# A change to a kernel

A Trainium2 kernel in raw Bass. Each change is traced through the code before it is run; then its result is given, and at the end why.

## The inputs

From the reference program:

~~~python
kernel_name = 'mk_adj_ffn_d1_adj_r2_10da6a'
_drawn_inputs = setup_inputs
def setup_inputs(seed: int=0):
    np.random.seed(seed)
    _w = jnp.asarray
    def _rec_inputs():
        import jax
        import jax.numpy as jnp
        _gk = jax.random.key(seed)
        x = -0.0002928 + 1 * jax.random.normal(jax.random.fold_in(_gk, 1), (128, 64, 128), jnp.float32)
        _a = jax.random.bernoulli(jax.random.fold_in(_gk, 2), 0.125, (64, 64))
        _a = jnp.logical_or(_a, jnp.swapaxes(_a, -1, -2))
        _a = jnp.logical_or(_a, jnp.eye(64, dtype=bool))
        adj = _a.astype(jnp.int32)
        return (x, adj)
    x, adj = _rec_inputs()
    def _L0_gnn_setup():
        import jax, jax.numpy as jnp
        import numpy as np
        ALPHA = 0.2
        key = jax.random.key(seed)
        k1, k2, k3, k4 = jax.random.split(key, 4)
        B, N, Din, Dout = (8, 1024, 128, 128)
        h = jax.random.normal(k1, (B, N, Din), dtype=jnp.float32)
        adj = jax.random.randint(k2, (N, N), 0, 2, dtype=jnp.int32)
        w_bound = float(np.sqrt(6.0 / (Din + Dout)))
        a_bound = float(np.sqrt(6.0 / (2 * Dout + 1)))
        W = jax.random.uniform(k3, (Din, Dout), dtype=jnp.float32, minval=-w_bound, maxval=w_bound)
        a = jax.random.uniform(k4, (2 * Dout, 1), dtype=jnp.float32, minval=-a_bound, maxval=a_bound)
        return {'h': h, 'adj': adj, 'W': W, 'a': a}
    _L0_gnn_all = _L0_gnn_setup()
    _L0_gnn_in = {k: v for k, v in _L0_gnn_all.items() if k in ('W', 'a')}
    del _L0_gnn_all
    def _L0_ffn_setup():
        import jax, jax.numpy as jnp
        import numpy as np
        B, S, D, H, E, K = (8, 4096, 128, 512, 8, 2)
        key = jax.random.key(seed)
        ks = jax.random.split(key, 7)
        s_in = 1.0 / np.sqrt(D)
        s_hid = 1.0 / np.sqrt(H)
        return {'x': jax.random.normal(ks[0], (B, S, D), dtype=jnp.float32), 'Wg': jax.random.uniform(ks[1], (E, D), jnp.float32, -s_in, s_in), 'bg': jax.random.uniform(ks[2], (E,), jnp.float32, -s_in, s_in), 'W1': jax.random.uniform(ks[3], (E, H, D), jnp.float32, -s_in, s_in), 'b1': jax.random.uniform(ks[4], (E, H), jnp.float32, -s_in, s_in), 'W2': jax.random.uniform(ks[5], (E, D, H), jnp.float32, -s_hid, s_hid), 'b2': jax.random.uniform(ks[6], (E, D), jnp.float32, -s_hid, s_hid)}
    _L0_ffn_all = _L0_ffn_setup()
    _L0_ffn_in = {k: v for k, v in _L0_ffn_all.items() if k in ('Wg', 'bg', 'W1', 'b1', 'W2', 'b2')}
    del _L0_ffn_all
    return {'x': x, 'adj': adj, 'L0_gnn_W': _L0_gnn_in['W'], 'L0_gnn_a': _L0_gnn_in['a'], 'L0_ffn_Wg': _L0_ffn_in['Wg'], 'L0_ffn_bg': _L0_ffn_in['bg'], 'L0_ffn_W1': _L0_ffn_in['W1'], 'L0_ffn_b1': _L0_ffn_in['b1'], 'L0_ffn_W2': _L0_ffn_in['W2'], 'L0_ffn_b2': _L0_ffn_in['b2']}
def setup_inputs(seed=0):
    import zlib
    import numpy as np
    out = dict(_drawn_inputs(seed))
    spreads = {}
    factors = {'L0_ffn_b1': 4.006, 'L0_ffn_b2': 3.186}
    for name, (base, spread) in spreads.items():
        noise = np.random.default_rng([zlib.crc32(name.encode()), seed]).standard_normal(out[name].shape)
        drawn = base * np.exp(spread * noise) if base else spread * noise
        out[name] = jnp.asarray(drawn.astype(out[name].dtype))
    for name, factor in factors.items():
        out[name] = (out[name] * factor).astype(out[name].dtype)
    return out
~~~

## The kernel

This version passes the check below. Parts that the changes do not touch are left out, as marked.

~~~python
import concourse.bass as bass
from concourse import mybir
from contextlib import ExitStack
F32 = mybir.dt.float32
F32R = mybir.dt.float32r
BF16 = mybir.dt.bfloat16
I32 = mybir.dt.int32
U32 = mybir.dt.uint32
ALU = mybir.AluOpType
ACT = mybir.ActivationFunctionType
AX = mybir.AxisListType.X
P = 128
NODES = 64
TOKENS = 128 * NODES
D = 128
H = 512
E = 8
SUB = 4
GROUP = SUB * P
GROUPS = TOKENS // GROUP
HC = H // P
WEIGHT, ID = D, D + 1
ROW = D + 2
CAP = TOKENS + GROUP
EPS = 1e-5
SLOPE = 0.2
BATCHES = [slice(0, 1), slice(1, 4), slice(4, 8), slice(8, 12), slice(12, GROUPS)]
BATCH = 4
FULL = TOKENS // GROUP
BUFS = 4
QUADS = 7
POOL_SUMS = 4
EARLY_SUMS = 6
STAGES = 5
MASKED = -1e30
META = 4
FIRST = 1
C_IDENT = 0
C_BEFORE = C_IDENT + P
C_EXPERT = C_BEFORE + P
C_BASE = C_EXPERT + 2 * SUB * E
C_TOKEN = C_BASE + SUB * E
C_PAD = C_TOKEN + 2 * SUB
C_FULL = C_PAD + SUB
C_END = C_FULL + FULL
def shape_constants(np):
    c = np.zeros((P, C_END), np.float32)
    c[:, C_IDENT:C_IDENT + P] = np.eye(P)
    c[:, C_BEFORE:C_BEFORE + P] = np.triu(np.ones((P, P)), 1)
    c[:, C_EXPERT:C_BASE] = np.tile(np.arange(E), 2 * SUB)
    c[:, C_BASE:C_TOKEN] = np.tile(np.arange(E) * CAP, SUB)
    for k in range(2):
        c[:, C_TOKEN + k * SUB:C_TOKEN + (k + 1) * SUB] = (np.arange(P)[:, None] * SUB + np.arange(SUB)[None, :]
                                                           + k * TOKENS - GROUP)
    c[:, C_PAD:C_FULL] = 2 * TOKENS + np.arange(P)[:, None] * SUB + np.arange(SUB)[None, :]
    c[:, C_FULL:C_END] = GROUP * (np.arange(FULL) + 1)
    return c
def gnn_moe_kernel(nc, x, adj, w, wt, a, wg_t, bg, w1_t, b1_t, w2_t, b2_t, consts, out):
    ctx = ExitStack()
    with ctx:
        def sb(name, shape, dt=F32):
            return ctx.enter_context(nc.sbuf_tensor(name, shape, dt))
        def sem(name):
            return ctx.enter_context(nc.semaphore(name))
        slots = nc.dram_tensor("expert_slots", [E * CAP, ROW], F32, kind="Internal").ap()
        moe_rows = nc.dram_tensor("moe_rows", [2 * TOKENS + GROUP, D], F32, kind="Internal").ap()
# ... lines 67 to 72 left out
        ident_b = sb("ident_b", [P, P], BF16)
        before_b = sb("before_b", [P, P], BF16)
        ones_b = sb("ones_b", [P, P], BF16)
        minus_half = sb("minus_half", [P, BATCH, SUB])
        act_scratch = sb("act_scratch", [P, 1])
        pool_scratch = sb("pool_scratch", [P, 1])
        w_sb = sb("w_sb", [P, D])
# ... lines 80 to 84 left out
        mask_b = sb("mask_b", [P, SUB, P], BF16)
# ... lines 86 to 95 left out
        pad_rows = sb("pad_rows", [P, SUB, ROW])
# ... lines 97 to 99 left out
        var1 = sb("var1", [P, GROUPS, SUB])
        rstd1 = sb("rstd1", [P, GROUPS, SUB])
        bn2 = sb("bn2", [P, SUB, 6])
        mv2 = sb("mv2", [P, SUB, 2])
        var2 = sb("var2", [P, SUB])
        rstd2 = sb("rstd2", [P, SUB])
        shift = sb("shift", [P, SUB])
        xn1 = sb("xn1", [P, SUB, D])
        xn1_t = sb("xn1_t", [P, GROUP])
        z = sb("z", [P, SUB, P])
        wh = sb("wh", [P, SUB, D])
# ... lines 111 to 140 left out
        count_i = sb("count_i", [P, E], I32)
# ... lines 142 to 147 left out
        until_i = sb("until_i", [P, E + 2], I32)
# ... lines 149 to 164 left out
        def moe_in(k, g):
            free = E if k == 0 else E - 1
            home = ((w1_raw, w2_raw), (w1_hi, w1_lo, w2_hi))[k][g // free][:, g % free]
            return home.bitcast(F32) if len(home.shape) == 2 else home.bitcast(F32).rearrange("p c d -> p (c d)")
        bank = [ctx.enter_context(nc.psum_tensor(f"bank{n}", [P, 512], F32)) for n in range(8)]
        ps_t1, ps_z, ps_wh, ps_tp, ps_av, ps_t3, ps_route, ps_setup = bank
        ps_gate, ps_rank, ps_count = ps_route[:, 0:SUB * E], ps_setup[:, 0:SUB * E], ps_setup[:, 64:64 + E]
        ps_h = bank[0:4]
        ps_x, ps_y, ps_yt = bank[4:7]
        c_w = sem("c_w")
        c_wt = sem("c_wt")
# ... lines 176 to 192 left out
        pads_ok = sem("pads_ok")
# ... lines 194 to 199 left out
        var1_ok = sem("var1_ok")
        var2_ok = sem("var2_ok")
        rstd1_ok = sem("rstd1_ok")
        rstd2_ok = sem("rstd2_ok")
        shift_ok = sem("shift_ok")
        xn1_ok = sem("xn1_ok")
        xn1_ps = sem("xn1_ps")
# ... lines 207 to 209 left out
        z_ok = sem("z_ok")
# ... lines 211 to 224 left out
        xn2_ok = sem("xn2_ok")
        xn2_ps = sem("xn2_ps")
        xn2_t_ok = sem("xn2_t_ok")
        gate_ps = sem("gate_ps")
        logit_ok = sem("logit_ok")
# ... lines 230 to 255 left out
        table_ok = sem("table_ok")
        pads_out = sem("pads_out")
        pad0_out = sem("pad0_out")
# ... lines 259 to 279 left out
        scattered = [sem(f"scattered{b}") for b in range(BUFS)]
        def tiles(ap):
            return ap[:, :].rearrange("p (t j) -> p t j", t=SUB)
        def later(n):
            return not isinstance(n, int) or n > 0
        def by_steps(eng, step):
            def at(t):
                step(t, [t - n if 0 <= t - n < GROUPS else None for n in range(STAGES)], t % 2, t // 2)
            for t in range(6):
                at(t)
            with eng.Fori(3, GROUPS // 2) as m:
                for q in range(2):
                    step(2 * m + q, [2 * m + (q - n) for n in range(STAGES)], q, m)
            for t in range(GROUPS, GROUPS + STAGES - 1):
                at(t)
        def block_bounds(eng):
            eng.wait_ge(table_ok, 1)
            return [0] + [eng.value_load(until_i[0:1, e:e + 1], min_val=1, max_val=TOKENS * 2 // GROUP + E)
                          for e in range(E)]
        def pairs_and_rest(eng):
            eng.wait_ge(table_ok, 1)
            return [eng.value_load(until_i[0:1, E + n:E + n + 1], min_val=1, max_val=most) for n, most in ((0, E), (1, 2))]
        def all_sent(eng, pairs, rest):
            for b in range(2):
                eng.wait_ge(scattered[b], pairs * (16 * SUB) + 16 * SUB * QUADS)
            eng.wait_ge(scattered[2], rest * (16 * SUB) + 16 * SUB * QUADS)
            eng.wait_ge(scattered[3], 16 * SUB * (QUADS + 1))
        block = ctx.enter_context(nc.Block())
        @block.sync
        def _(sp):
# ... lines 310 to 329 left out
            def pass_on(m, q):
                g = 2 * m + q
                xn2_due, sent, passed = [v if isinstance(v, int) else nc.snap(v) for v in
                                         (SUB * g + SUB, 16 * 2 * SUB * m, 32 * g)]
                sp.wait_ge(xn2_ok, xn2_due)
                if later(m):
                    sp.wait_ge(rows_out[q], sent)
                if later(g):
                    sp.wait_ge(rowx_ok, passed)
                for k in range(2):
                    sp.dma_start(rows[q][:, k, :, 0:D], xn2[q][:, :, :]).then_inc(rowx_ok, 16)
            for q in range(2):
                pass_on(0, q)
            with sp.Fori(1, GROUPS // 2) as m:
                for q in range(2):
                    pass_on(m, q)
            sp.wait_ge(pads_ok, 1)
            sp.wait_ge(table_ok, 1)
            n = sp.value_load(count_i[0:1, 0:1], min_val=0, max_val=TOKENS)
            sp.dma_start(slots[bass.ds(n, GROUP), :].rearrange("(p s) r -> p s r", s=SUB), pad_rows[:, :, :]).then_inc(pad0_out, 16)
            bounds = block_bounds(sp)
            sp.wait_ge(pad0_out, 16)
            def load_block(first_row, i):
                sp.wait_ge(xs_ps, i + FIRST)
                sp.wait_ge(meta_ok, i + FIRST)
                sp.dma_start(xs[:, :, :], slots[bass.ds(first_row, GROUP), :].rearrange("(p s) r -> p s r", s=SUB)
                             ).then_inc(xs_in, 16)
            with sp.Fori(0, bounds[1]) as i:
                own = nc.s_assert_within(i, 0, FULL - 1, skip_runtime_bounds_check_because="an expert has at most TOKENS tokens")
                for q in range(2):
                    due = sp.value_load(due_i[0:1, bass.ds(own, 1), q], min_val=16 * 2 * SUB, max_val=16 * 2 * SUB * (GROUPS // 2))
                    sp.wait_ge(rows_out[q], due)
                    sp.sem_inc(due_met, 1)
                load_block(own * GROUP, i)
            sp.wait_ge(pads_out, 16 * (E - 1))
            for q in range(2):
                sp.wait_ge(rows_out[q], 16 * 2 * SUB * (GROUPS // 2))
            for e in range(1, E):
                with sp.Fori(bounds[e], bounds[e + 1]) as i:
                    row = nc.s_assert_within((i - bounds[e]) * GROUP + e * CAP, e * CAP, (e + 1) * CAP - GROUP,
                                             skip_runtime_bounds_check_because="an expert has at most TOKENS tokens")
                    load_block(row, i)
            sp.wait_ge(xs_in, bounds[E] * 16)
            sp.sem_inc(xs_in, 16)
            def read_plane(k, g):
                sp.dma_start(moe_in(k, g), moe_groups[k, g]).then_inc((moe_got, moe_got1)[k][g], 16)
            sp.wait_ge(landed, bounds[E - 1])
            sp.sem_inc(due_met, 1)
            for g in range(GROUPS):
# ... lines 379 to 388 left out
        @block.gpsimd
        def _(pool):
            nc.gpsimd.memset(adj_i[:, :], 0).then_inc(int_zeros, 1)
            nc.gpsimd.memset(minus_half[:, :, :], -0.5)
            nc.gpsimd.memset(pad_rows[:, :, :], 0.0).then_inc(row_zeros, 1)
            pool.wait_ge(c_cst, 16)
            pool.wait_ge(row_zeros, 1)
            nc.gpsimd.tensor_copy(pad_rows[:, :, ID].bitcast(I32), cst[:, C_PAD:C_FULL]).then_inc(pads_ok, 1)
            def first_rstd(b):
                n = BATCHES[b].stop - BATCHES[b].start
                pool.wait_ge(var1_ok, b + 1)
                nc.gpsimd.tensor_tensor(rstd1[:, BATCHES[b], :], var1[:, BATCHES[b], :], minus_half[:, 0:n, :], ALU.pow
                                        ).then_inc(rstd1_ok, 1)
            def step(t, groups, q, m):
                _, _, gx, _, gr = groups
                if isinstance(t, int) and t == 0:
                    first_rstd(0)
                if gx is not None:
                    pool.wait_ge(var2_ok, gx + 1)
                    if later(gx):
                        pool.wait_ge(xn2_ok, SUB * gx)
                    nc.gpsimd.tensor_tensor(rstd2[:, :], var2[:, :], minus_half[:, 0, :], ALU.pow).then_inc(rstd2_ok, 1)
                if isinstance(t, int) and t + 1 < len(BATCHES):
                    first_rstd(t + 1)
                if gr is not None:
                    pool.wait_ge(slot_ok, gr + 1)
                    pool.wait_ge(rowx_ok, 32 * (gr + 1))
                    pool.sem_inc(stood, 1)
                    for k in range(2):
                        for j in range(SUB):
                            nc.gpsimd.indirect_dma_start(
                                out=slots, out_offset=bass.IndirectOffsetOnAxis(
                                    ap=slot_i[q][:, k * SUB + j:k * SUB + j + 1], axis=0),
                                in_=rows[q][:, k, j, :], in_offset=None).then_inc(rows_out[q], 16)
            by_steps(pool, step)
            pairs, rest = pairs_and_rest(pool)
            def send_rows(i, b):
                pool.wait_ge(ys_ok, i + (FIRST + 2))
                pool.sem_inc(stood, 1)
                for t in range(SUB):
                    nc.gpsimd.indirect_dma_start(
                        out=moe_rows, out_offset=bass.IndirectOffsetOnAxis(ap=ysi[b][:, t:t + 1], axis=0),
                        in_=ys[b][:, t, :], in_offset=None).then_inc(scattered[b], 16)
            def land(b, sent):
                pool.wait_ge(scattered[b], sent * (16 * SUB))
                pool.sem_inc(landed, 1)
            def pool_sum(g):
                pool.wait_ge(moe_got[g], 16)
                x2 = x_all[:, g, :, :].rearrange("p s d -> p (s d)")
                nc.gpsimd.tensor_tensor(x2, x2, moe_in(0, g), ALU.add).then_inc(pool_sum_ok, 1)
# ... lines 439 to 456 left out
                pool_sum(g)
        @block.scalar
        def _(act):
            act.wait_ge(c_cst, 16)
            nc.scalar.copy(act_scratch[:, :], cst[:, 0:1]).then_inc(yb_ok, FIRST)
            def high_halves(e):
                act.wait_ge(c_w1, 16)
                act.wait_ge(c_w2, 16)
                nc.scalar.copy(w1_hi[:, bass.ds(e, 1), :].rearrange("p e h -> p (e h)"),
                               w1_raw[:, bass.ds(e, 1), :].rearrange("p e h -> p (e h)"))
                nc.scalar.copy(w2_hi[:, bass.ds(e, 1), :, :].rearrange("p e c d -> p (e c d)"),
                               w2_raw[:, bass.ds(e, 1), :, :].rearrange("p e c d -> p (e c d)")).then_inc(hi_ok, 1)
            act.wait_ge(wa_ps, 1)
            nc.scalar.copy(w_a[:, :, :], ps_setup[:, 0:2 * P].rearrange("p (k j) -> p k j", k=2)).then_inc(wa_ok, 1)
            def step(t, groups, q, m):
                g0, g1, gx, gl, _ = groups
                if g1 is not None:
                    act.wait_ge(neg_ok, g1 + 1)
                    if later(g1):
                        act.wait_ge(prob_ps, g1)
                    for j in range(SUB):
                        nc.scalar.activation(prob[:, j, :], score[:, j, :], ACT.Exp, bias=neg_max[:, j:j + 1],
                                             accum_out=psum_row[:, j:j + 1]).then_inc(exp_ok, 1)
                if g1 is not None:
                    act.wait_ge(prob_ps, g1 + 1)
                    if later(g1):
                        act.wait_ge(av_ps, g1)
                    nc.scalar.copy(prob_t[:, :, :], tiles(ps_tp)).then_inc(prob_t_ok, 1)
                if g0 is not None:
                    act.wait_ge(xn1_ps, g0 + 1)
                    if later(g0):
                        act.wait_ge(wh_ps, g0)
                    nc.scalar.copy(xn1_t[:, :], ps_t1[:, :]).then_inc(xn1_t_ok, 1)
                if gl is not None:
                    act.wait_ge(gap_ok, gl + 1)
                    nc.scalar.activation(gap_e[:, :], gap[:, :], ACT.Exp).then_inc(gape_ok, 1)
                if g1 is not None:
                    act.wait_ge(av_ps, g1 + 1)
                    act.wait_ge(inv_ok, g1 + 1)
                    if later(g1):
                        act.wait_ge(xr_ok, g1)
                        act.wait_ge(u_ok, g1)
                    for j in range(SUB):
                        last = nc.scalar.activation(hrelu[:, j, :], tiles(ps_av)[:, j, :], ACT.Relu, scale=inv_sum[:, j:j + 1])
                    last.then_inc(hrelu_ok, 1)
                    for j in range(SUB):
                        last = nc.scalar.activation(hexp[:, j, :], tiles(ps_av)[:, j, :], ACT.Exp, scale=inv_sum[:, j:j + 1])
                    last.then_inc(hexp_ok, 1)
                if g0 is not None:
                    act.wait_ge(z_ps, g0 + 1)
                    if later(g0):
                        act.wait_ge(score_ok, g0)
                    nc.scalar.copy(z[:, :, :], tiles(ps_z)).then_inc(z_ok, 1)
                if gx is not None:
                    act.wait_ge(shift_ok, gx + 1)
                    if later(gx - 1):
                        act.wait_ge(rowx_ok, 32 * (gx - 1))
                    for j in range(SUB):
                        nc.scalar.activation(xn2[q][:, j, :], x_all[:, bass.ds(gx, 1), j, :].rearrange("p g d -> p (g d)"), ACT.Identity, bias=shift[:, j:j + 1],
                                             scale=rstd2[:, j:j + 1]).then_inc(xn2_ok, 1)
                if gx is not None:
                    act.wait_ge(xn2_ps, gx + 1)
                    if later(gx):
                        act.wait_ge(gate_ps, gx)
                    nc.scalar.copy(xn2_t[:, :], ps_t3[:, :]).then_inc(xn2_t_ok, 1)
                if g0 is not None:
                    act.wait_ge(wh_ps, g0 + 1)
                    nc.scalar.copy(wh[:, :, :], tiles(ps_wh)).then_inc(wh_ok, 1)
                if not isinstance(t, int) and q == 0:
                    high_halves(m - 3)
                if isinstance(t, int) and GROUPS <= t < GROUPS + 3:
                    high_halves(t - GROUPS + 5)
            by_steps(act, step)
            bounds = block_bounds(act)
            act.wait_ge(c_b1, 16)
            act.wait_ge(c_b2, 16)
            def round_x(i):
                act.wait_ge(xs_ps, i + FIRST + 1)
                nc.scalar.copy(xh[:, :], ps_x[:, :]).then_inc(xh_ok, 1)
            round_x(0)
            act.wait_ge(pads_ok, 1)
            for e in range(1, E):
                n = act.value_load(count_i[0:1, e:e + 1], min_val=0, max_val=TOKENS)
                act.dma_start(slots[bass.ds(n + e * CAP, GROUP), :].rearrange("(p s) r -> p s r", s=SUB),
                              pad_rows[:, :, :]).then_inc(pads_out, 16)
            for e in range(E):
                with act.Fori(bounds[e], bounds[e + 1]) as i:
                    for c in range(HC):
                        act.wait_ge(h_ps, HC * i + (c + 1))
                        nc.scalar.activation(hr[c], ps_h[c][:, :], ACT.Relu, bias=b1_sb[:, e, c:c + 1]
# ... lines 547 to 559 left out
        def _(dve):
# ... lines 561 to 581 left out
            def first_stats(b):
                for g in range(BATCHES[b].start, BATCHES[b].stop):
                    dve.wait_ge(x_in[g % 2], 16 * (g // 2 + 1))
                    for j in range(SUB):
                        last = nc.vector.bn_stats(bn1[:, g - BATCHES[b].start, j, :], x_all[:, g, j, :])
                last.then_inc(stats1_ok, 1)
                dve.wait_ge(stats1_ok, b + 1)
                for g in range(BATCHES[b].start, BATCHES[b].stop):
                    for j in range(SUB):
                        last = nc.vector.bn_aggr(mv1[:, g, j, :], bn1[:, g - BATCHES[b].start, j, :])
                last.then_inc(aggr1_ok, 1)
                dve.wait_ge(aggr1_ok, b + 1)
                nc.vector.tensor_scalar(var1[:, BATCHES[b], :], mv1[:, BATCHES[b], :, 1], EPS, None, ALU.add).then_inc(var1_ok, 1)
            def step(t, groups, q, m):
                g0, g1, gx, gl, gr = groups
                if isinstance(t, int) and t == 0:
                    first_stats(0)
                if gr is not None:
                    dve.wait_ge(rank_ps, gr + 1)
                    dve.wait_ge(base_ok, gr + 1)
                    nc.vector.tensor_tensor(rank[:, :, :], ps_rank.rearrange("p (t e) -> p t e", t=SUB),
                                            base[:, :, :], ALU.add).then_inc(rank_ok, 1)
                    nc.vector.tensor_tensor(count_f[:, bass.ds(gr + 1, 1), :].rearrange("p g e -> p (g e)"), ps_count,
                                            count_f[:, bass.ds(gr, 1), :].rearrange("p g e -> p (g e)"), ALU.add
# ... lines 606 to 653 left out
                if gl is not None:
                    if later(gl):
                        dve.wait_ge(rowid_ok, gl)
                        dve.wait_ge(token_ok, gl)
                    nc.vector.tensor_scalar(token_f[:, :, :], token_f[:, :, :], float(GROUP), None, ALU.add).then_inc(token_ok, 1)
                if gx is not None:
                    for j in range(SUB):
                        last = nc.vector.bn_aggr(mv2[:, j, :], bn2[:, j, :])
                    last.then_inc(aggr2_ok, 1)
                if gx is not None:
                    dve.wait_ge(aggr2_ok, gx + 1)
                    nc.vector.tensor_scalar(var2[:, :], mv2[:, :, 1], EPS, None, ALU.add).then_inc(var2_ok, 1)
                if g0 is not None:
                    if not later(t - 6):
                        dve.wait_ge(rstd1_ok, 1 + sum(g0 >= batch.start for batch in BATCHES[1:]))
                    if later(g0):
                        dve.wait_ge(xn1_ps, g0)
# ... lines 671 to 709 left out
                    nc.vector.tensor_tensor(chosen_b[:, :, :], chosen[:, 0, :, :], chosen[:, 1, :, :], ALU.add
                                            ).then_inc(chosenb_ok, 1)
                if gx is not None:
                    dve.wait_ge(rstd2_ok, gx + 1)
                    if later(gx):
                        dve.wait_ge(xn2_ok, SUB * gx)
                    nc.vector.scalar_tensor_tensor(shift[:, :], mv2[:, :, 0], -1.0, rstd2[:, :], ALU.mult, ALU.mult
                                                   ).then_inc(shift_ok, 1)
                if gl is not None:
                    dve.wait_ge(gape_ok, gl + 1)
                    nc.vector.tensor_scalar(gap_1[:, :], gap_e[:, :], 1.0, None, ALU.add).then_inc(gap1_ok, 1)
                if gl is not None:
                    if later(m + (q - 2)):
                        dve.wait_ge(rows_out[1 - q], 16 * 2 * SUB * (m + (q - 2)))
                    dve.wait_ge(gap1_ok, gl + 1)
                    nc.vector.reciprocal(rows[1 - q][:, 0, :, WEIGHT], gap_1[:, :]).then_inc(p1_ok, 1)
                    dve.wait_ge(p1_ok, gl + 1)
                    nc.vector.tensor_tensor(rows[1 - q][:, 1, :, WEIGHT], gap_e[:, :], rows[1 - q][:, 0, :, WEIGHT], ALU.mult
                                            ).then_inc(p2_ok, 1)
                    dve.wait_ge(token_ok, gl + 1)
                    dve.wait_ge(above_ok, gl + 1)
                    nc.vector.scalar_tensor_tensor(rows[1 - q][:, 0, :, ID].bitcast(I32), above[:, :], float(TOKENS), token_f[:, 0, :],
                                                   ALU.mult, ALU.add)
                    nc.vector.scalar_tensor_tensor(rows[1 - q][:, 1, :, ID].bitcast(I32), above[:, :], -float(TOKENS), token_f[:, 1, :],
                                                   ALU.mult, ALU.add).then_inc(rowid_ok, 1)
                if isinstance(t, int) and t + 1 < len(BATCHES):
                    first_stats(t + 1)
                if not isinstance(t, int) and q == 1:
                    low_halves(m - 3)
                if isinstance(t, int) and GROUPS < t < GROUPS + 4:
                    low_halves(t - GROUPS + 4)
            def low_halves(e):
                dve.wait_ge(hi_ok, e + 1)
                for lo, raw, hi in ((w1_lo[:, bass.ds(e, 1), :], w1_raw[:, bass.ds(e, 1), :], w1_hi[:, bass.ds(e, 1), :]),
                                    (w2_lo[:, bass.ds(e, 1), :, :], w2_raw[:, bass.ds(e, 1), :, :],
                                     w2_hi[:, bass.ds(e, 1), :, :])):
                    flat = "p e h -> p (e h)" if raw is not None and len(raw.shape) == 3 else "p e c d -> p (e c d)"
                    last = nc.vector.tensor_tensor(lo.rearrange(flat), raw.rearrange(flat), hi.rearrange(flat).bitcast(F32),
                                                   ALU.subtract)
                last.then_inc(lo_ok, 1)
# ... lines 750 to 782 left out
            def low_x(i):
                dve.wait_ge(xh_ok, i + 1)
                nc.vector.tensor_tensor(xl[:, :], ps_x[:, :], xh[:, :].bitcast(F32), ALU.subtract).then_inc(xl_ok, 1)
            def keep_meta(i):
                dve.wait_ge(xs_in, 16 * (i + 1))
                nc.vector.tensor_copy(meta[:, bass.ds(i & (META - 1), 1), :, :].rearrange("p n t k -> p (n t) k"),
                                      xs[:, :, WEIGHT:ROW]).then_inc(meta_ok, 1)
            def weigh(i, b, sent):
                kept = (i + META) & (META - 1)
                dve.wait_ge(meta_ok, i + FIRST + 1)
                dve.wait_ge(yt_ps, i + 2)
                if later(sent):
                    dve.wait_ge(scattered[b], sent * (16 * SUB))
                nc.vector.tensor_tensor(ys[b][:, :, :], tiles(ps_yt), meta[:, bass.ds(kept, 1), :, 0].rearrange("p n t -> p (n t)")
                                        [:, :, None].to_broadcast([P, SUB, D]), ALU.mult)
                nc.vector.tensor_copy(ysi[b][:, :], meta[:, bass.ds(kept, 1), :, 1].rearrange("p n t -> p (n t)").bitcast(I32)
                                      ).then_inc(ys_ok, 1)
# ... lines 800 to 814 left out
            def turn(i, b, sent):
                halve_hidden(i + 1)
                weigh(i, b, sent)
# ... lines 818 to 839 left out
            def low_sum(g):
                dve.wait_ge(moe_got[g], 16)
                x2 = x_all[:, g, :, :].rearrange("p s d -> p (s d)")
                nc.vector.tensor_tensor(x2, x2, moe_in(0, g), ALU.add).then_inc(sum_ok, 1)
# ... lines 844 to 848 left out
            for g in range(GROUPS):
# ... lines 850 to 854 left out
                x2 = x_all[:, g, :, :].rearrange("p s d -> p (s d)")
                nc.vector.tensor_tensor(x2, x2, moe_in(1, g), ALU.add).then_inc(final_ok, 1)
        @block.tensor
        def _(pe):
            pe.wait_ge(c_cst, 16)
            pe.wait_ge(c_wt, 16)
            pe.wait_ge(a_rep_ok, 1)
            nc.tensor.matmul(ps_setup[:, 0:P], wt_sb[:, :], a_rep[:, 0, :], start=True, stop=True).then_inc(xs_ps, FIRST)
            nc.tensor.matmul(ps_setup[:, P:2 * P], wt_sb[:, :], a_rep[:, 1, :], start=True, stop=True).then_inc(wa_ps, 1)
            def step(t, groups, q, m):
                g0, g1, gx, gl, _ = groups
                if g1 is not None:
                    if later(g1):
                        pe.wait_ge(prob_t_ok, g1)
                    for j in range(SUB):
                        pe.wait_ge(exp_ok, SUB * g1 + (j + 1))
                        last = nc.tensor.transpose(tiles(ps_tp)[:, j, :], prob[:, j, :], ident)
                    last.then_inc(prob_ps, 1)
# ... lines 873 to 909 left out
                                                start=False, stop=j == SUB - 1)
                    last.then_inc(z_ps, 1)
                if gx is not None:
                    if later(gx):
                        pe.wait_ge(xn2_t_ok, gx)
                    for j in range(SUB):
                        pe.wait_ge(xn2_ok, SUB * gx + (j + 1))
                        last = nc.tensor.transpose(tiles(ps_t3)[:, j, :], xn2[q][:, j, :], ident)
                    last.then_inc(xn2_ps, 1)
# ... lines 919 to 935 left out
                                                start=True, stop=True)
                    last.then_inc(gate_ps, 1)
            by_steps(pe, step)
            bounds = block_bounds(pe)
            def transpose_x(i):
                pe.wait_ge(xs_in, 16 * (i + 1))
                for t in range(SUB):
                    last = nc.tensor.transpose(ps_x[:, t * P:(t + 1) * P], xs[:, t, 0:D], ident)
                last.then_inc(xs_ps, 1)
            def transpose_y(i):
                pe.wait_ge(yb_ok, i + (FIRST + 1))
                pe.wait_ge(ys_ok, i + (1 + FIRST))
                for t in range(SUB):
                    last = nc.tensor.transpose(ps_yt[:, t * D:(t + 1) * D], yb[:, t * P:(t + 1) * P], ident)
                last.then_inc(yt_ps, 1)
# ... lines 951 to 976 left out
def kernel(x, adj, L0_gnn_W, L0_gnn_a, L0_ffn_Wg, L0_ffn_bg, L0_ffn_W1, L0_ffn_b1, L0_ffn_W2, L0_ffn_b2):
# ... lines 978 to 980 left out
    def laid(v):
        return np.ascontiguousarray(v)
# ... lines 983 to 998 left out
    aps = {n: nc.dram_tensor(n, v.shape, mybir.dt.from_np(v.dtype), kind="ExternalInput").ap() for n, v in arrays.items()}
    out = nc.dram_tensor("out", (TOKENS, D), F32, kind="ExternalOutput").ap()
# ... lines 1001 to 1004 left out
~~~

## The check

Each version is built for the chip and then run in the instruction-level simulator with its race detector on. The run must end, and the outputs must be finite and agree with the reference within bounds. A version can fail by a data race, a semaphore race, a deadlock, NaN or inf, wrong values, a read of memory that it has not written, or a refusal by the build. The simulator fills memory that was never written with NaN and refuses most reads of bytes that still belong to an earlier tile.

## Change 1, to the kernel above

~~~diff
--- before.py
+++ after.py
@@ -30,6 +30,7 @@
 BUFS = 4
 QUADS = 7
 POOL_SUMS = 4
+FILL_STEP, FILL_NORM, FILL_TABLE = 4, 10, 28
 EARLY_SUMS = 6
 STAGES = 5
 MASKED = -1e30
@@ -73,7 +74,9 @@
         ident_b = sb("ident_b", [P, P], BF16)
         before_b = sb("before_b", [P, P], BF16)
         ones_b = sb("ones_b", [P, P], BF16)
-        minus_half = sb("minus_half", [P, BATCH, SUB])
+        log_v = sb("log_v", [P, BATCH, SUB])
+        root = sb("root", [P, BATCH, SUB])
+        square = sb("square", [P, BATCH, SUB])
         act_scratch = sb("act_scratch", [P, 1])
         pool_scratch = sb("pool_scratch", [P, 1])
         w_sb = sb("w_sb", [P, D])
@@ -104,6 +107,9 @@
         var2 = sb("var2", [P, SUB])
         rstd2 = sb("rstd2", [P, SUB])
         shift = sb("shift", [P, SUB])
+        log2_v = sb("log2_v", [P, SUB])
+        root2 = sb("root2", [P, SUB])
+        square2 = sb("square2", [P, SUB])
         xn1 = sb("xn1", [P, SUB, D])
         xn1_t = sb("xn1_t", [P, GROUP])
         z = sb("z", [P, SUB, P])
@@ -169,6 +175,7 @@
         bank = [ctx.enter_context(nc.psum_tensor(f"bank{n}", [P, 512], F32)) for n in range(8)]
         ps_t1, ps_z, ps_wh, ps_tp, ps_av, ps_t3, ps_route, ps_setup = bank
         ps_gate, ps_rank, ps_count = ps_route[:, 0:SUB * E], ps_setup[:, 0:SUB * E], ps_setup[:, 64:64 + E]
+        ps_fill = ps_route[:, P:SUB * P]
         ps_h = bank[0:4]
         ps_x, ps_y, ps_yt = bank[4:7]
         c_w = sem("c_w")
@@ -200,6 +207,12 @@
         var1_ok = sem("var1_ok")
         var2_ok = sem("var2_ok")
         rstd1_ok = sem("rstd1_ok")
+        log1_ok = sem("log1_ok")
+        root1_ok = sem("root1_ok")
+        square1_ok = sem("square1_ok")
+        log2_ok = sem("log2_ok")
+        root2_ok = sem("root2_ok")
+        square2_ok = sem("square2_ok")
         rstd2_ok = sem("rstd2_ok")
         shift_ok = sem("shift_ok")
         xn1_ok = sem("xn1_ok")
@@ -285,17 +298,18 @@
         def by_steps(eng, step):
             def at(t):
                 step(t, [t - n if 0 <= t - n < GROUPS else None for n in range(STAGES)], t % 2, t // 2)
-            for t in range(6):
+            for t in range(E):
                 at(t)
-            with eng.Fori(3, GROUPS // 2) as m:
+            with eng.Fori(E // 2, GROUPS // 2) as m:
                 for q in range(2):
                     step(2 * m + q, [2 * m + (q - n) for n in range(STAGES)], q, m)
             for t in range(GROUPS, GROUPS + STAGES - 1):
                 at(t)
+        def block_bound(eng, e):
+            return eng.value_load(until_i[0:1, e:e + 1], min_val=1, max_val=TOKENS * 2 // GROUP + E)
         def block_bounds(eng):
             eng.wait_ge(table_ok, 1)
-            return [0] + [eng.value_load(until_i[0:1, e:e + 1], min_val=1, max_val=TOKENS * 2 // GROUP + E)
-                          for e in range(E)]
+            return [0] + [block_bound(eng, e) for e in range(E)]
         def pairs_and_rest(eng):
             eng.wait_ge(table_ok, 1)
             return [eng.value_load(until_i[0:1, E + n:E + n + 1], min_val=1, max_val=most) for n, most in ((0, E), (1, 2))]
@@ -347,24 +361,25 @@
             sp.wait_ge(table_ok, 1)
             n = sp.value_load(count_i[0:1, 0:1], min_val=0, max_val=TOKENS)
             sp.dma_start(slots[bass.ds(n, GROUP), :].rearrange("(p s) r -> p s r", s=SUB), pad_rows[:, :, :]).then_inc(pad0_out, 16)
-            bounds = block_bounds(sp)
-            sp.wait_ge(pad0_out, 16)
             def load_block(first_row, i):
                 sp.wait_ge(xs_ps, i + FIRST)
                 sp.wait_ge(meta_ok, i + FIRST)
                 sp.dma_start(xs[:, :, :], slots[bass.ds(first_row, GROUP), :].rearrange("(p s) r -> p s r", s=SUB)
                              ).then_inc(xs_in, 16)
+            bounds = [0, block_bound(sp, 0)]
             with sp.Fori(0, bounds[1]) as i:
                 own = nc.s_assert_within(i, 0, FULL - 1, skip_runtime_bounds_check_because="an expert has at most TOKENS tokens")
                 for q in range(2):
                     due = sp.value_load(due_i[0:1, bass.ds(own, 1), q], min_val=16 * 2 * SUB, max_val=16 * 2 * SUB * (GROUPS // 2))
                     sp.wait_ge(rows_out[q], due)
                     sp.sem_inc(due_met, 1)
+                sp.wait_ge(pad0_out, 16)
                 load_block(own * GROUP, i)
-            sp.wait_ge(pads_out, 16 * (E - 1))
             for q in range(2):
                 sp.wait_ge(rows_out[q], 16 * 2 * SUB * (GROUPS // 2))
             for e in range(1, E):
+                bounds.append(block_bound(sp, e))
+                sp.wait_ge(pads_out, 16 * e)
                 with sp.Fori(bounds[e], bounds[e + 1]) as i:
                     row = nc.s_assert_within((i - bounds[e]) * GROUP + e * CAP, e * CAP, (e + 1) * CAP - GROUP,
                                              skip_runtime_bounds_check_because="an expert has at most TOKENS tokens")
@@ -389,27 +404,12 @@
         @block.gpsimd
         def _(pool):
             nc.gpsimd.memset(adj_i[:, :], 0).then_inc(int_zeros, 1)
-            nc.gpsimd.memset(minus_half[:, :, :], -0.5)
             nc.gpsimd.memset(pad_rows[:, :, :], 0.0).then_inc(row_zeros, 1)
             pool.wait_ge(c_cst, 16)
             pool.wait_ge(row_zeros, 1)
             nc.gpsimd.tensor_copy(pad_rows[:, :, ID].bitcast(I32), cst[:, C_PAD:C_FULL]).then_inc(pads_ok, 1)
-            def first_rstd(b):
-                n = BATCHES[b].stop - BATCHES[b].start
-                pool.wait_ge(var1_ok, b + 1)
-                nc.gpsimd.tensor_tensor(rstd1[:, BATCHES[b], :], var1[:, BATCHES[b], :], minus_half[:, 0:n, :], ALU.pow
-                                        ).then_inc(rstd1_ok, 1)
             def step(t, groups, q, m):
-                _, _, gx, _, gr = groups
-                if isinstance(t, int) and t == 0:
-                    first_rstd(0)
-                if gx is not None:
-                    pool.wait_ge(var2_ok, gx + 1)
-                    if later(gx):
-                        pool.wait_ge(xn2_ok, SUB * gx)
-                    nc.gpsimd.tensor_tensor(rstd2[:, :], var2[:, :], minus_half[:, 0, :], ALU.pow).then_inc(rstd2_ok, 1)
-                if isinstance(t, int) and t + 1 < len(BATCHES):
-                    first_rstd(t + 1)
+                gr = groups[4]
                 if gr is not None:
                     pool.wait_ge(slot_ok, gr + 1)
                     pool.wait_ge(rowx_ok, 32 * (gr + 1))
@@ -457,6 +457,7 @@
                 pool_sum(g)
         @block.scalar
         def _(act):
+            nc.scalar.preload_act_table_set("natural_log_exp_and_others")
             act.wait_ge(c_cst, 16)
             nc.scalar.copy(act_scratch[:, :], cst[:, 0:1]).then_inc(yb_ok, FIRST)
             def high_halves(e):
@@ -468,8 +469,18 @@
                                w2_raw[:, bass.ds(e, 1), :, :].rearrange("p e c d -> p (e c d)")).then_inc(hi_ok, 1)
             act.wait_ge(wa_ps, 1)
             nc.scalar.copy(w_a[:, :, :], ps_setup[:, 0:2 * P].rearrange("p (k j) -> p k j", k=2)).then_inc(wa_ok, 1)
+            def first_root(b):
+                n = BATCHES[b].stop - BATCHES[b].start
+                act.wait_ge(var1_ok, b + 1)
+                if b > 0:
+                    act.wait_ge(rstd1_ok, b)
+                nc.scalar.activation(log_v[:, 0:n, :], var1[:, BATCHES[b], :], ACT.Ln).then_inc(log1_ok, 1)
+                act.wait_ge(log1_ok, b + 1)
+                nc.scalar.activation(root[:, 0:n, :], log_v[:, 0:n, :], ACT.Exp, scale=-0.5).then_inc(root1_ok, 1)
             def step(t, groups, q, m):
                 g0, g1, gx, gl, _ = groups
+                if isinstance(t, int) and t == 0:
+                    first_root(0)
                 if g1 is not None:
                     act.wait_ge(neg_ok, g1 + 1)
                     if later(g1):
@@ -490,6 +501,11 @@
                 if gl is not None:
                     act.wait_ge(gap_ok, gl + 1)
                     nc.scalar.activation(gap_e[:, :], gap[:, :], ACT.Exp).then_inc(gape_ok, 1)
+                if gx is not None:
+                    act.wait_ge(var2_ok, gx + 1)
+                    nc.scalar.activation(log2_v[:, :], var2[:, :], ACT.Ln).then_inc(log2_ok, 1)
+                    act.wait_ge(log2_ok, gx + 1)
+                    nc.scalar.activation(root2[:, :], log2_v[:, :], ACT.Exp, scale=-0.5).then_inc(root2_ok, 1)
                 if g1 is not None:
                     act.wait_ge(av_ps, g1 + 1)
                     act.wait_ge(inv_ok, g1 + 1)
@@ -522,24 +538,26 @@
                 if g0 is not None:
                     act.wait_ge(wh_ps, g0 + 1)
                     nc.scalar.copy(wh[:, :, :], tiles(ps_wh)).then_inc(wh_ok, 1)
-                if not isinstance(t, int) and q == 0:
-                    high_halves(m - 3)
-                if isinstance(t, int) and GROUPS <= t < GROUPS + 3:
-                    high_halves(t - GROUPS + 5)
+                if isinstance(t, int) and t + 1 < len(BATCHES):
+                    first_root(t + 1)
+                if not isinstance(t, int):
+                    high_halves(2 * m + (q - E))
             by_steps(act, step)
-            bounds = block_bounds(act)
+            act.wait_ge(table_ok, 1)
+            act.wait_ge(pads_ok, 1)
             act.wait_ge(c_b1, 16)
             act.wait_ge(c_b2, 16)
             def round_x(i):
                 act.wait_ge(xs_ps, i + FIRST + 1)
                 nc.scalar.copy(xh[:, :], ps_x[:, :]).then_inc(xh_ok, 1)
             round_x(0)
-            act.wait_ge(pads_ok, 1)
-            for e in range(1, E):
-                n = act.value_load(count_i[0:1, e:e + 1], min_val=0, max_val=TOKENS)
-                act.dma_start(slots[bass.ds(n + e * CAP, GROUP), :].rearrange("(p s) r -> p s r", s=SUB),
-                              pad_rows[:, :, :]).then_inc(pads_out, 16)
+            bounds = [0]
             for e in range(E):
+                bounds.append(block_bound(act, e))
+                if e + 1 < E:
+                    n = act.value_load(count_i[0:1, e + 1:e + 2], min_val=0, max_val=TOKENS)
+                    act.dma_start(slots[bass.ds(n + (e + 1) * CAP, GROUP), :].rearrange("(p s) r -> p s r", s=SUB),
+                                  pad_rows[:, :, :]).then_inc(pads_out, 16)
                 with act.Fori(bounds[e], bounds[e + 1]) as i:
                     for c in range(HC):
                         act.wait_ge(h_ps, HC * i + (c + 1))
@@ -592,6 +610,16 @@
                 last.then_inc(aggr1_ok, 1)
                 dve.wait_ge(aggr1_ok, b + 1)
                 nc.vector.tensor_scalar(var1[:, BATCHES[b], :], mv1[:, BATCHES[b], :, 1], EPS, None, ALU.add).then_inc(var1_ok, 1)
+            def first_rstd(b):
+                n = BATCHES[b].stop - BATCHES[b].start
+                dve.wait_ge(root1_ok, b + 1)
+                nc.vector.tensor_tensor(square[:, 0:n, :], root[:, 0:n, :], root[:, 0:n, :], ALU.mult).then_inc(square1_ok, 1)
+                dve.wait_ge(square1_ok, 2 * b + 1)
+                nc.vector.scalar_tensor_tensor(square[:, 0:n, :], square[:, 0:n, :], -0.5, var1[:, BATCHES[b], :], ALU.mult, ALU.mult
+                                               ).then_inc(square1_ok, 1)
+                dve.wait_ge(square1_ok, 2 * b + 2)
+                nc.vector.scalar_tensor_tensor(rstd1[:, BATCHES[b], :], square[:, 0:n, :], 1.5, root[:, 0:n, :], ALU.add, ALU.mult
+                                               ).then_inc(rstd1_ok, 1)
             def step(t, groups, q, m):
                 g0, g1, gx, gl, gr = groups
                 if isinstance(t, int) and t == 0:
@@ -664,7 +692,8 @@
                     dve.wait_ge(aggr2_ok, gx + 1)
                     nc.vector.tensor_scalar(var2[:, :], mv2[:, :, 1], EPS, None, ALU.add).then_inc(var2_ok, 1)
                 if g0 is not None:
-                    if not later(t - 6):
+                    if isinstance(t, int) and t < len(BATCHES):
+                        first_rstd(t)
                         dve.wait_ge(rstd1_ok, 1 + sum(g0 >= batch.start for batch in BATCHES[1:]))
                     if later(g0):
                         dve.wait_ge(xn1_ps, g0)
@@ -710,22 +739,34 @@
                     nc.vector.tensor_tensor(chosen_b[:, :, :], chosen[:, 0, :, :], chosen[:, 1, :, :], ALU.add
                                             ).then_inc(chosenb_ok, 1)
                 if gx is not None:
-                    dve.wait_ge(rstd2_ok, gx + 1)
-                    if later(gx):
-                        dve.wait_ge(xn2_ok, SUB * gx)
-                    nc.vector.scalar_tensor_tensor(shift[:, :], mv2[:, :, 0], -1.0, rstd2[:, :], ALU.mult, ALU.mult
-                                                   ).then_inc(shift_ok, 1)
+                    dve.wait_ge(root2_ok, gx + 1)
+                    nc.vector.tensor_tensor(square2[:, :], root2[:, :], root2[:, :], ALU.mult).then_inc(square2_ok, 1)
                 if gl is not None:
                     dve.wait_ge(gape_ok, gl + 1)
                     nc.vector.tensor_scalar(gap_1[:, :], gap_e[:, :], 1.0, None, ALU.add).then_inc(gap1_ok, 1)
+                if gx is not None:
+                    dve.wait_ge(square2_ok, 2 * gx + 1)
+                    nc.vector.scalar_tensor_tensor(square2[:, :], square2[:, :], -0.5, var2[:, :], ALU.mult, ALU.mult
+                                                   ).then_inc(square2_ok, 1)
                 if gl is not None:
                     if later(m + (q - 2)):
                         dve.wait_ge(rows_out[1 - q], 16 * 2 * SUB * (m + (q - 2)))
                     dve.wait_ge(gap1_ok, gl + 1)
                     nc.vector.reciprocal(rows[1 - q][:, 0, :, WEIGHT], gap_1[:, :]).then_inc(p1_ok, 1)
+                if gx is not None:
+                    dve.wait_ge(square2_ok, 2 * gx + 2)
+                    if later(gx):
+                        dve.wait_ge(xn2_ok, SUB * gx)
+                    nc.vector.scalar_tensor_tensor(rstd2[:, :], square2[:, :], 1.5, root2[:, :], ALU.add, ALU.mult).then_inc(rstd2_ok, 1)
+                if gl is not None:
                     dve.wait_ge(p1_ok, gl + 1)
                     nc.vector.tensor_tensor(rows[1 - q][:, 1, :, WEIGHT], gap_e[:, :], rows[1 - q][:, 0, :, WEIGHT], ALU.mult
                                             ).then_inc(p2_ok, 1)
+                if gx is not None:
+                    dve.wait_ge(rstd2_ok, gx + 1)
+                    nc.vector.scalar_tensor_tensor(shift[:, :], mv2[:, :, 0], -1.0, rstd2[:, :], ALU.mult, ALU.mult
+                                                   ).then_inc(shift_ok, 1)
+                if gl is not None:
                     dve.wait_ge(token_ok, gl + 1)
                     dve.wait_ge(above_ok, gl + 1)
                     nc.vector.scalar_tensor_tensor(rows[1 - q][:, 0, :, ID].bitcast(I32), above[:, :], float(TOKENS), token_f[:, 0, :],
@@ -734,10 +775,8 @@
                                                    ALU.mult, ALU.add).then_inc(rowid_ok, 1)
                 if isinstance(t, int) and t + 1 < len(BATCHES):
                     first_stats(t + 1)
-                if not isinstance(t, int) and q == 1:
-                    low_halves(m - 3)
-                if isinstance(t, int) and GROUPS < t < GROUPS + 4:
-                    low_halves(t - GROUPS + 4)
+                if not isinstance(t, int):
+                    low_halves(2 * m + (q - E))
             def low_halves(e):
                 dve.wait_ge(hi_ok, e + 1)
                 for lo, raw, hi in ((w1_lo[:, bass.ds(e, 1), :], w1_raw[:, bass.ds(e, 1), :], w1_hi[:, bass.ds(e, 1), :]),
@@ -861,9 +900,14 @@
             pe.wait_ge(a_rep_ok, 1)
             nc.tensor.matmul(ps_setup[:, 0:P], wt_sb[:, :], a_rep[:, 0, :], start=True, stop=True).then_inc(xs_ps, FIRST)
             nc.tensor.matmul(ps_setup[:, P:2 * P], wt_sb[:, :], a_rep[:, 1, :], start=True, stop=True).then_inc(wa_ps, 1)
+            def fill(n):
+                for _ in range(n):
+                    nc.tensor.matmul(ps_fill.rearrange("p (t j) -> p t j", j=P), ident_b[:, :], mask_b[:, 0:SUB - 1, :],
+                                     start=True, stop=True)
             def step(t, groups, q, m):
                 g0, g1, gx, gl, _ = groups
                 if g1 is not None:
+                    fill(FILL_STEP)
                     if later(g1):
                         pe.wait_ge(prob_t_ok, g1)
                     for j in range(SUB):
@@ -910,6 +954,7 @@
                                                 start=False, stop=j == SUB - 1)
                     last.then_inc(z_ps, 1)
                 if gx is not None:
+                    fill(FILL_NORM)
                     if later(gx):
                         pe.wait_ge(xn2_t_ok, gx)
                     for j in range(SUB):
@@ -936,6 +981,8 @@
                                                 start=True, stop=True)
                     last.then_inc(gate_ps, 1)
             by_steps(pe, step)
+            pe.wait_ge(table_ok, 1)
+            fill(FILL_TABLE)
             bounds = block_bounds(pe)
             def transpose_x(i):
                 pe.wait_ge(xs_in, 16 * (i + 1))
~~~

### Trace

1. The hunks, in order.
 - Constants: `FILL_STEP, FILL_NORM, FILL_TABLE = 4, 10, 28`.
 - SBUF: `minus_half` goes. `log_v`, `root`, `square` ([128,4,4]) and `log2_v`, `root2`, `square2` ([128,4]) arrive.
 - PSUM: `ps_fill = ps_route[:, 128:512]`, bank 6. Six new semaphores.
 - `by_steps`: eight peeled steps, then `Fori(4, 8)`. `block_bound` is split out of `block_bounds`.
 - SP: bounds load lazily, `pad0_out` is waited inside the loop, `pads_out` per expert.
 - Pool: both `pow` paths go.
 - ACT: table preload, `first_root`, Ln and Exp for `var2`, `high_halves(2m+q-8)`, pad DMAs spread over experts.
 - DVE: `first_rstd`, a Newton step for `rstd2`, moved `shift`, `low_halves(2m+q-8)`.
 - PE: `fill` at three places.

2. Does the arithmetic match power -0.5? `root` = exp(-0.5·ln v). `square` becomes root², then root²·(-0.5)·v, and `rstd1` is (square + 1.5)·root. That is y(1.5 - 0.5vy²), one Newton step for 1/sqrt(v). Since v = variance + 1e-5, Ln has a positive input. The Trainium skill's ScalarE page puts ln and exp together in `natural_log_exp_and_others`, so the preload names a fitting set. The values hold.

3. Does the first batch chain run? DVE `first_stats(0)` raises `var1_ok` to 1. ACT `first_root(0)` waits for 1, writes `log_v`, waits `log1_ok` 1, writes `root`, and `root1_ok` is 1. DVE `first_rstd(0)` waits 1, then `square1_ok` 1 and 2, then `rstd1_ok` is 1. At the end of step 0 DVE runs `first_stats(1)` and ACT runs `first_root(1)`, which waits `var1_ok` 2 and `rstd1_ok` 1. Both come from DVE step 0. At t=4, `first_root(4)` has run at the end of ACT step 3, n=4 fits `BATCH`, and `square1_ok` waits are 9 and 10. No cycle.

4. Are the shared batch buffers reused safely? `root` is rewritten after `act.wait_ge(rstd1_ok, b)`, which follows DVE's last read. `log_v` was last read by the Exp behind `root1_ok`, which DVE waited for before that `rstd1_ok`. `square` in batch b follows `root1_ok` b+1, hence `rstd1_ok` b. Closed by the `rstd1_ok` wait.

5. DVE now waits `rstd1_ok` only for t up to 4, with values 1,2,2,2,3. Are batches 3 and 4 covered? Groups 4 to 7 need value 3, met at t=4. Groups 8 to 11 need 4, which `first_root(4)` waited before giving `root1_ok` 5, consumed by DVE at t=4. Batch 4 is written at t=4 and first read at t=12. DVE is strict FIFO, and later waits such as `dve.wait_ge(rstd2_ok, gx + 1)` cover a DVE instruction issued after the write. The stale window of adjacent instructions is long past.

6. Second norm, gx=0 at t=2. DVE raises `var2_ok` to 1; ACT writes `log2_v`, then `root2`. DVE waits `root2_ok` 1, `square2_ok` 1, `square2_ok` 2, then writes `rstd2`, waits `rstd2_ok` 1 and writes `shift`. At gx=8, waits are 9, 17, 18, and `xn2_ok` 32 before `rstd2` is overwritten. ACT rewrites `root2` after having waited `shift_ok` gx in the previous step, which follows both DVE readers. `var2` is rewritten by DVE after `root2_ok`, hence after the Ln. All orders close.

7. Does interleaving cause a hang? ACT needs `gap_ok` and `var2_ok` before producing `root2_ok`. `var2` precedes the DVE wait in print. `gap` is not in the printed tail after that wait, so its unprinted production lies earlier. The moved `shift` now stands behind `rows_out[1 - q]`. At step t that buffer was sent by Pool at step t-1 for group t-5, which needs an `xn2` made at step t-3. No path returns to this `shift`.

8. Weight halves: m=4..7 with q=0,1 gives e=0..7, eight each for high and low, as before. Low waits `hi_ok` e+1, produced at the end of ACT's same step, which needs nothing from the next DVE step.

9. Pad DMAs. At e=0 ACT issues expert 1's pad, then runs expert 0's blocks; SP waits `pads_out` 16 before expert 1. At e=1 ACT issues expert 2's pad, and SP waits 32. Last: e=6 issues expert 7's, and SP waits 112. Could a later pad's increments fill an earlier wait, against which the Trainium skill's DMA page warns? `round_x(0)` before the loop implies rounding one block ahead, but the in-loop call is among left-out lines 547 to 559. If it runs there, ending expert e-1's loop needs expert e's first block, loaded after the 16·e wait, so pad e+1 is issued later than the wait is met. The deciding line is left out.

10. Lazy bounds: SP has already waited `table_ok` for `count_i`; ACT waits it explicitly. `bounds[E]` and `bounds[E - 1]` exist when used. Pad rows begin at the expert's count, beyond scattered rows, and CAP has 512 spare rows. `pad0_out` at 16 repeats harmlessly.

11. `fill` operands: bf16 `ident_b` against `mask_b[:, 0:3, :]`, 384 fp32 columns, one bank, legal for TensorE. The first fill is at t=1, after step 0's PE work. The writer of `mask_b` and PE's wait for it are in left-out lines. The z accumulation shown with `start=False` suggests prior use in step 0, but cannot prove it.

12. Does fill damage gate? `ps_gate` is columns 0:32 and fill covers 128:512, so no byte overlaps. `start=True` clears only status bits, and the printed gate matmul is `start=True, stop=True`, so nothing accumulates across a fill. Later `ps_yt` in bank 6 is written by PE after `fill(28)`, in order.

13. Can fill meet a reader of bank 6? After `last.then_inc(gate_ps, 1)` the next step opens with `fill(FILL_STEP)` and no wait. A reader of `ps_gate` released by `gate_ps` may read the same bank and quadrants while fill writes. The Trainium skill's PSUM page makes that a collision on the chip even at disjoint columns. The reading instruction is in a left-out part of DVE `step`. On bytes there is no race; on banks there is an unordered pair. This remains the main exposure.

14. Weighing: norms, counts, halves and pads close or lean on unseen lines consistent with the printed ones. The riskiest new access is the fill write to bank 6 beside a `ps_gate` read. Its bytes are separated by `ps_fill = ps_route[:, P:SUB * P]`, though its bank is not. The forecast leans narrowly to a pass, with a bank conflict the clear alternative.

Verdict before the run: it passes the check (chance of passing: 60 in 100).

### Result

The version failed with a data race.

~~~text
PsumBankConflict: PSUM bank conflict (core 0): DVE READ(bank6) and the earlier PE WRITE(bank6) both use PSUM bank 6, partitions 0-31, and nothing orders them: the earlier instruction is PE instruction #90 and engine DVE is only synchronized with PE instructions through #86.
Prior Instruction I-4333 :  PE Matmult out=[dt.float32@bank6_set+128:[[512, 128], [1, 384]]] in=[dt.bfloat16@mask_b_set:[[512, 128], [1, 384]], dt.bfloat16@ident_b_set:[[128, 128], [1, 128]]] start_tensor_calc=True stop_tensor_calc=True tile_size=(128, 128) tile_position=(0, 0) 
Current Instruction I-2415 : DVE TensorTensor wait:S[gate_ps]>=1 out=[dt.float32@logit_set:[[32, 128], [1, 32]]] in=[dt.float32@bank6_set:[[512, 128], [1, 32]], dt.float32@bg_sb_set:[[8, 128], [0, 4], [1, 8]]] op=AluOpType.add  update:S[logit_ok]++1
~~~

## Trying a fix

Step 13: PE #90, writing `bank6` from column 128, is a fill; DVE's 32-column read, released by `gate_ps` >= 1, knows PE only through #86. `FILL_NORM` may share the exposure. Fills need banks PE has seen freed: `ps_tp` after `prob_t_ok`, `ps_t3` after `xn2_t_ok`.

~~~diff
--- before.py
+++ after.py
@@ -176,5 +176,4 @@
         ps_t1, ps_z, ps_wh, ps_tp, ps_av, ps_t3, ps_route, ps_setup = bank
         ps_gate, ps_rank, ps_count = ps_route[:, 0:SUB * E], ps_setup[:, 0:SUB * E], ps_setup[:, 64:64 + E]
-        ps_fill = ps_route[:, P:SUB * P]
         ps_h = bank[0:4]
         ps_x, ps_y, ps_yt = bank[4:7]
@@ -901,14 +900,14 @@
             nc.tensor.matmul(ps_setup[:, 0:P], wt_sb[:, :], a_rep[:, 0, :], start=True, stop=True).then_inc(xs_ps, FIRST)
             nc.tensor.matmul(ps_setup[:, P:2 * P], wt_sb[:, :], a_rep[:, 1, :], start=True, stop=True).then_inc(wa_ps, 1)
-            def fill(n):
+            def fill(n, ps):
                 for _ in range(n):
-                    nc.tensor.matmul(ps_fill.rearrange("p (t j) -> p t j", j=P), ident_b[:, :], mask_b[:, 0:SUB - 1, :],
+                    nc.tensor.matmul(tiles(ps)[:, 0:SUB - 1, :], ident_b[:, :], mask_b[:, 0:SUB - 1, :],
                                      start=True, stop=True)
             def step(t, groups, q, m):
                 g0, g1, gx, gl, _ = groups
                 if g1 is not None:
-                    fill(FILL_STEP)
                     if later(g1):
                         pe.wait_ge(prob_t_ok, g1)
+                    fill(FILL_STEP, ps_tp)
                     for j in range(SUB):
                         pe.wait_ge(exp_ok, SUB * g1 + (j + 1))
@@ -955,7 +954,7 @@
                     last.then_inc(z_ps, 1)
                 if gx is not None:
-                    fill(FILL_NORM)
                     if later(gx):
                         pe.wait_ge(xn2_t_ok, gx)
+                    fill(FILL_NORM, ps_t3)
                     for j in range(SUB):
                         pe.wait_ge(xn2_ok, SUB * gx + (j + 1))
@@ -983,5 +982,6 @@
             by_steps(pe, step)
             pe.wait_ge(table_ok, 1)
-            fill(FILL_TABLE)
+            pe.wait_ge(xn2_t_ok, GROUPS)
+            fill(FILL_TABLE, ps_t3)
             bounds = block_bounds(pe)
             def transpose_x(i):
~~~

Each fill now follows the wait for ACT's last printed read of its bank, and the next transposes overwrite all four tiles before the next copy is released. The final wait asks for 32 increments, one per group, so it can be met. No wait on a later DVE step is added. The remaining risk is a second fault hidden so far, likely in the pads or the left-out expert loops; a pass is favoured. Chance of passing: 71 in 100.

The patched version passed the check.

The run confirms that filling `ps_tp` and `ps_t3` removes the conflict in the check; the patched version was not run on a chip. It cures the fault and keeps every fill. That `FILL_NORM` was exposed was not shown: lines before it are left out. The forecast's "32 increments" should be 16, since `GROUPS = TOKENS // GROUP`. No transposes into `ps_t3` follow the table fill; bank 5 becomes `ps_y`. For group 0 the fills follow no such wait, and no earlier read of `ps_tp` or `ps_t3` is printed. That no left-out line reads these banks in another engine beside a fill, and that the first write to `ps_y` overwrites what the fill left, cannot be read here; the run reported nothing there.

## Why change 1 failed

The rule is the one that step 13 cites: engines must be ordered by bank and quadrant, not by address. Before the change, no filler touched bank 6. In the printed lines PE's per-group work there was the gate matmuls, whose reuse wait likely stands in the lines left out before them. On a chip the fault would appear when the write and the read overlap in time (not run).

The trace in hindsight. Step 13 reached the unordered pair, and step 14 set it below a narrow pass with "Its bytes are separated by `ps_fill = ps_route[:, P:SUB * P]`, though its bank is not". Byte separation was allowed to outweigh the bank rule that step 13 had just cited.

Step 13 rightly placed the reader in a left-out part of DVE `step`, but said only that it may read while fill writes. The printed code supports that placing: the ACT step is printed whole and never reads `ps_gate`, and Pool cannot access PSUM, so the consumer must be DVE. With no wait between the gate's increment and the next step's `fill(FILL_STEP)`, that was enough to forecast the conflict.

Step 12's column arithmetic is right but answers only overwriting and status bits. Step 9's open question about `pads_out` concerns lines the patched version keeps, and its run reported nothing there.

To carry over. When filler matmuls are put into unused columns of a PSUM bank, look for the waits that order each one, before or after, against every read or write by another engine of that bank and quadrant. Disjoint columns do not replace those waits.
